# A change to a kernel

A Trainium2 kernel in raw Bass. Each change is traced through the code before it is run; then its result is given, and at the end why.

## The inputs

The reference program's inputs, by name, type and shape:

~~~text
x: float32 [50000, 128]
src: int32 [12500]
dst: int32 [12500]
edge_attr_64: float32 [12500, 64]
edge_weight: float32 [12500]
L1_gnn_Wg: float32 [128, 64]
L1_gnn_Wi: float32 [128, 128]
L1_gnn_bi: float32 [128]
L1_gnn_Wj: float32 [128, 128]
L1_gnn_bj: float32 [128]
L1_gnn_Wv: float32 [128, 128]
L1_gnn_bv: float32 [128]
L1_gnn_gate: float32 [128]
L1_gnn_res_W1: float32 [3, 128, 128]
L1_gnn_res_b1: float32 [3, 128]
L1_gnn_res_W2: float32 [3, 128, 128]
L1_gnn_res_b2: float32 [3, 128]
~~~

## The kernel

This version passes the check below. Parts that the changes do not touch are left out, as marked.

~~~python
import math
from contextlib import ExitStack
import concourse.bass as bass
from concourse import mybir
ALU = mybir.AluOpType
ACT = mybir.ActivationFunctionType
F32 = mybir.dt.float32
BF16 = mybir.dt.bfloat16
I32 = mybir.dt.int32
P = 128
TPG = 4
GW = TPG * P
DIG = 256
CHAINS = 5
BANKS = 8
# ... lines 16 to 19 left out
def gnn_kernel(nc, x, src, dst, attr, weight, Wg, Wi, bi, Wj, bj, Wv, bv, gate, W1, b1, W2, b2, out):
    N, F = x.shape
# ... lines 22 to 24 left out
    ET = -(-E // GW) * TPG
    EP = ET * P
    EG = ET // TPG
    FULLT, TAIL = E // P, E % P
    NG = -(-N // GW)
    ZROW = EP
    PW = 4 + R
    def dram(name, shape, dt):
        return nc.dram_tensor(name, shape, dt, kind="Internal").ap()
    ptr_table = dram("ptr_table", (2 * P * DIG, 1), I32)
# ... lines 35 to 37 left out
    with ExitStack() as ctx:
        def sb(name, shape, dt=F32):
            return ctx.enter_context(nc.sbuf_tensor(name, shape, dt))
        def sem(name):
            return ctx.enter_context(nc.semaphore(name))
        bank = ctx.enter_context(nc.psum_tensor("bank", [P, 8, GW], F32))
        ident = sb("ident", [P, P])
# ... lines 45 to 52 left out
        def carve_s(shape, dt=F32):
# ... lines 54 to 58 left out
        below = carve_s([P, P])
# ... lines 60 to 63 left out
        earlier = carve_s([P, P])
        ones = carve_s([P, P])
        hi_no = carve_s([P, 2])
        w_nat = carve_s([P, len(order), P])
# ... lines 68 to 77 left out
        G = sb("G", [P, EP])
        rows_nat = carve_s([P, 2, P], I32)
        w_rows = carve_s([P, P])
        rows_f = carve_s([P, 4, P])
        rows_i = carve_s([P, 2, P], I32)
        e_cols = carve_s([P, 5, ET])
        meta = sb("meta", [P, ET, 4])
        out_idx = sb("out_idx", [P, ET], I32)
        src_rows = row_buf[:].bitcast(I32)
        payload = masks[:, 0:ET * PW].rearrange("p (t w) -> p t w", w=PW)
        payload_i = masks[:].bitcast(I32)[:, 0:ET * PW].rearrange("p (t w) -> p t w", w=PW)
# ... lines 89 to 94 left out
        oh_hi, oh_lo = ([[carve(DIG // 2, BF16) for _ in range(TPG)] for _ in range(2)] for _ in range(2))
        hi_row = [carve(GW, I32) for _ in range(2)]
        oh_hiT = [[carve(GW) for _ in range(2)] for _ in range(2)]
        acc_a, acc_b = carve(TPG), carve(TPG)
        cum = [carve(2 * DIG) for _ in range(2)]
        hist, incl, base, ptr_f = (carve(2 * DIG) for _ in range(4))
        zeros = carve(DIG)
        offs = carve(2)
        ptr_i = carve(2 * DIG, I32)
        digits = carve(DIG // 2, BF16)
        dst_idx, pos_idx = carve(ET, I32), carve(ET, I32)
        pos = carve(ET)
# ... lines 107 to 122 left out
        attr_in, attrT = ([carve_e(2 * P) for _ in range(2)] for _ in range(2))
        near_space = edge_space[:, at_e[0] - 8 * P:at_e[0]]
        srcT, same_next, near_f, near_junk = (near_space[:, q * P:(q + 1) * P] for q in range(4))
# ... lines 126 to 132 stand in the diff
        stats_x = [sb(f"stats{i}", [P, TPG, 6])[:] for i in range(2)]
        stats_y = [X1[c][:, 0:6 * TPG].rearrange("p (j w) -> p j w", w=6) for c in range(CHAINS)]
        mv = [sb(f"mv{c}", [P, 2, TPG, 2]) for c in range(CHAINS)]
# ... lines 136 to 143 left out
        pads_set, rows_loaded, row_bcast = sem("pads_set"), sem("rows_loaded"), sem("row_bcast")
        pads_attr, attr_loaded = sem("pads_attr"), sem("attr_loaded")
        rows_split, cols_psum, cols_ready = sem("rows_split"), sem("cols_psum"), sem("cols_ready")
        idx_ready = sem("idx_ready")
        onehot_ready, hist_added = sem("onehot_ready"), sem("hist_added")
        scan_ready, offs_psum, ptr_ready, ptr_stored = sem("scan_ready"), sem("offs_psum"), sem("ptr_ready"), sem("ptr_stored")
        tile_onehots, onehotT_ready = sem("tile_onehots"), sem("onehotT_ready")
        cum_copied, cum_added, place_psum, place_read = sem("cum_copied"), sem("cum_added"), sem("place_psum"), sem("place_read")
        pos_ready, ptr_gathered, payload_set, scattered = sem("pos_ready"), sem("ptr_gathered"), sem("payload_set"), sem("scattered")
        meta_loaded, meta_split, near_psum, near_ready = sem("meta_loaded"), sem("meta_split"), sem("near_psum"), sem("near_ready")
        srcT_stored, srow_loaded, masks_ready = sem("srcT_stored"), sem("srow_loaded"), sem("masks_ready")
        zero_stored = sem("zero_stored")
        QS = 6
        gathered = [sem(f"gathered{q}") for q in range(QS)]
        near_read, seg_in, seg_mm, seg_taken = sem("near_read"), sem("seg_in"), sem("seg_mm"), sem("seg_taken")
        ends_loaded, fix_psum, fix_ready, fixed = sem("ends_loaded"), sem("fix_psum"), sem("fix_ready"), sem("fixed")
# ... lines 160 to 165 stand in the diff
              ("v", "stats", "mean", "var", "rstd", "turn", "x1", "xT", "exp_s", "s", "lin", "exp", "log", "sp",
               "attrT", "attr_copied", "g", "msg", "ends", "ends_taken")}
        act_done, dve_done, pe_done, pool_done = ([sem(f"{e}_done{c}") for c in range(CHAINS)] for e in ("act", "dve", "pe", "pool"))
        dve_front, pool_front = ([sem(f"{e}_front{c}") for c in range(CHAINS)] for e in ("dve", "pool"))
        dve_tail, turned, normed = ([sem(f"{e}{c}") for c in range(CHAINS)] for e in ("dve_tail", "turned", "normed"))
        edge_v = sem("edge_v")
# ... lines 172 to 175 left out
        GROUPS = NG + EG
# ... lines 177 to 198 left out
        WINDOW = 57.85
        GAP = WINDOW / CHAINS
        DUE = {"load": 23.15, "stats 1": 35.17, "mean 1": 38.59, "var 1": 39.95, "rstd 1": 40.19, "x1": 45.11, "xT": 46.58,
# ... lines 202 to 204 left out
               ("max", 3): 65.27, ("lin", 3): 66.08, ("exp", 4): 67.55, ("ln", 4): 68.19, ("max", 4): 69.28, ("lin", 4): 70.18,
               ("exp", 5): 72.39, ("cap", 5): 73.64, ("ln", 5): 74.13, ("max", 5): 74.91, ("lin", 5): 75.77, ("exp", 6): 77.55,
               ("ln", 6): 78.19, ("max", 6): 79.22, ("lin", 6): 80.42, ("exp", 7): 81.69, ("cap", 7): 82.84, ("ln", 7): 83.44,
               ("max", 7): 84.22, "y": 85.02, "add": 87.80, "stats 2": 89.06, "mean 2": 90.45, "var 2": 91.0, "rstd 2": 91.2, "turn": 93.0,
               "norm": 94.0, "store": 107.50, ("move out", 0): 110.00, ("move out", 1): 112.90, ("move out", 2): 115.80, ("move out", 3): 118.70, "v": 34.47, "u0": 52.9}
        def in_turn(node_ops, edge_ops):
            placed = [(DUE[op] + i * GAP, op, i) for op in node_ops for i in range(GROUPS)] + edge_ops
            return sorted(placed, key=lambda q: q[0])
        def norm_on_act(i):
            return True
        def of_group(i):
            return ("node" if i < NG else "edge"), i // CHAINS, i % CHAINS
        MOVE_PACE = 1.72
        LANDED = 4.5
        LATER = {"mask": -1.9, "seg in": -1.2, "take": 2.2, "total": 3.2, "fix": 6.5, "fix add": 1.7, "fix move": 2.4, "next round": 6.0,
                 "msg xT": 8.0, "msg lin": 8.0, "attrT": -6.0, "msg v": -7.5, "msg stats": 0.7, "msg mean": 1.9, "msg var": 2.5, "msg rstd": 2.8,
                 "msg turn": 4.6, "msg x1": 5.0, "attr": -8.0, "source rows": 1.0, "mask again": 6.9, "attr copy": 1.6, "msg exp s": 1.8,
                 "msg ln s": 2.4, "msg exp": 4.1, "msg ln": 4.7, "msg max": 5.5, "msg g": 6.3, "msg gate": 7.6, "msg ends": 7.7, "ends taken": 1.6, "sources": 4.0}
        MSG_GAP = 11.57
# ... lines 224 to 236 stand in the diff
            for b in range(BANKS):
                ends = [ready] + [max(ready, end) for _, end, _ in spans[b]]
                starts = [start for start, _, _ in spans[b]] + [math.inf]
                found.append(next((t, b) for t, end in zip(ends, starts) if t + lasts <= end))
            t, b = min(found)
            spans[b].append((t, t + lasts, (job, arg)))
            spans[b].sort()
            bank_of[job, arg] = b
            on_pe.append((t, job, arg))
            return t, b
        def plan_moves(what, start):
            for t in range(ET):
                on_pool.append((start + t * MOVE_PACE, "move", (what, t)))
            return [start + ((g + 1) * TPG) * MOVE_PACE + LANDED for g in range(EG)]
        def plan_sums(k, ready):
# ... lines 252 to 259 left out
            on_sp.append((t + LATER["total"] + 0.2, "ends", k))
            t, b = take_bank(t + LATER["fix"], LATER["fix add"] + 0.5, "fix", k)
# ... lines 262 to 269 stand in the diff
        on_dve.append((near_t + 1.9, "near", None))
        on_sp.append((near_t + 3.0, "near", None))
# ... lines 272 to 275 left out
        for k in range(2):
            next_start = plan_sums(k + 1, plan_moves(k, next_start))
        landed = plan_moves(2, next_start)
        t_x = 0.0
        for m in range(EG):
            t_x, _ = take_bank(max(landed[m] + LATER["msg xT"], t_x + MSG_GAP), LATER["msg exp s"] + 0.8, "msg xT", m)
            t_a, _ = take_bank(t_x + LATER["attrT"], LATER["attr copy"] + 0.6, "attrT", m)
            t_u, _ = take_bank(t_x + LATER["msg lin"], LATER["msg gate"] + 0.8, "msg lin", m)
            t_e, _ = take_bank(t_u + LATER["msg ends"], LATER["ends taken"] + 0.5, "msg ends", m)
            t_v = t_x + LATER["msg v"]
            on_dve.append((t_v, "msg v", m))
            for op in ("msg stats", "msg mean", "msg var", "msg turn", "mask again"):
                on_dve.append((t_v + LATER[op], op, m))
# ... lines 289 to 301 left out
        t, _ = take_bank(t_e + 3.0, 2.4, "ends T", None)
        on_act.append((t + 1.6, "ends copy", None))
        on_sp.append((t + 2.4, "ends", 3))
        t, _ = take_bank(t + 3.5, 2.4, "fix", 3)
# ... lines 306 to 316 left out
        def y_of(use, c, of):
            return Y[(use * CHAINS + c) % 2] if of == "node" else masks[:, (use * CHAINS + c - NG) * GW:(use * CHAINS + c - NG + 1) * GW]
# ... lines 319 to 342 stand in the diff
            with nc.allow_non_contiguous_dma(reason="small columns"):
                for at_c, v in [(C_GATE, gate), (C_I, bi)] + [(C_1 + k, b1[k]) for k in range(RES)] + [(C_2 + k, b2[k]) for k in range(RES)]:
# ... lines 345 to 351 left out
            sp.dma_start(src_rows[:, 0:E], src.rearrange("(o e) -> o e", o=1).to_broadcast([P, E])).then_inc(row_bcast, 16)
            sp.dma_start(payload[:, 0:FULLT, 4:PW], attr[0:FULLT * P].rearrange("(t p) f -> p t f", p=P)).then_inc(attr_loaded, 16)
            sp.dma_start(payload[0:TAIL, FULLT, 4:PW], attr[FULLT * P:E]).then_inc(attr_loaded, 16)
            sp.wait_ge(consts, 1)
            for k in range(3):
                sp.dma_start(totals[k][ZROW:ZROW + 1, :], zero_row).then_inc(zero_stored, 16)
# ... lines 358 to 365 stand in the diff
                    of, use, c = of_group(i)
                    if i > 1:
                        sp.wait_ge(dve_front[(i - 2) % CHAINS], after(DVE_FRONT, (i - 2) // CHAINS, "x1"))
                    Xc = X[i % 2].rearrange("p (j f) -> p j f", f=F)
                    if of == "node":
                        sp.dma_start(Xc, x[bass.ds(node_row(i), GW), :].rearrange("(p j) f -> p j f", j=TPG)).then_inc(x_arrived[c], 16)
# ... lines 372 to 375 left out
                elif op == "store":
                    i = arg
                    of, use, c = of_group(i)
                    if of == "node":
                        sp.wait_ge(normed[c], use + 1)
                        if i == NG - 1:
# ... lines 382 to 387 stand in the diff
                        sp.dma_start(meta[:], sorted_rows.rearrange("(t p) w -> p t w", p=P)[:, :, 0:4]).then_inc(meta_loaded, 16)
                elif op == "near":
# ... lines 390 to 423 left out
        def _(pool):
            exact = dict(allow_small_or_imprecise_dtypes=True)
            pool.iota(col_minus_row[:], [[1, P]], base=0, channel_multiplier=-1, **exact).then_inc(iotas, 1)
            pool.iota(row_no[:], [[0, P]], base=0, channel_multiplier=1, **exact).then_inc(iotas, 1)
            pool.iota(digits, [[1, DIG]], base=0, channel_multiplier=0, **exact).then_inc(iotas, 1)
            pool.iota(hi_no[:], [[P, 2]], base=0, channel_multiplier=1, **exact).then_inc(iotas, 1)
            pool.iota(rows_nat[:, 0, :], [[1, P]], base=N - E, channel_multiplier=P).then_inc(pads_set, 1)
            pool.memset(rows_nat[:, 1, :], 0).then_inc(pads_set, 1)
            pool.memset(w_rows[:], 0.0).then_inc(pads_set, 1)
# ... lines 433 to 450 stand in the diff
                q = TURN[what] * EG + t // TPG
# ... lines 452 to 458 stand in the diff
                                            bass.IndirectOffsetOnAxis(ap=meta_i[:, t, 1:2], axis=0)).then_inc(done, 16)
                elif what == "sources":
                    if t % TPG == 0:
                        pool.wait_ge(masks_again, t // TPG + 1)
                    pool.indirect_dma_start(row_buf[:, tile(t)], None, x,
                                            bass.IndirectOffsetOnAxis(ap=meta_i[:, t, 0:1], axis=0)).then_inc(done, 16)
# ... lines 465 to 504 left out
                    pool.tensor_tensor(msg_rs, msg_ve, minus_half[:], ALU.pow).then_inc(ms["rstd"], 1)
# ... lines 506 to 510 left out
        def _(act):
# ... lines 512 to 517 left out
            act.wait_ge(wT_psum, 1)
            act.copy(wT[:, 0:TPG, :], bank[:, 0, :].rearrange("p (j f) -> p j f", f=P)).then_inc(wT_ready, 1)
# ... lines 520 to 532 stand in the diff
                    act.wait_ge(pe_done[c], after(PE_STEPS, use, "xT"))
                    act.activation(EL[c], bank[:, bank_of[arg, "xT"], :], ACT.Exp).then_inc(act_done[c], 1)
# ... lines 535 to 558 left out
                elif op == "norm":
# ... lines 560 to 564 left out
                    for j in range(TPG):
                        last = act.activation(Yc[:, tile(j)], Yc[:, tile(j)], ACT.Identity, bias=shift[c][:, j:j + 1], scale=rs[c][:, 1, j:j + 1])
                    last.then_inc(normed[c], 1)
                elif op == "msg x1":
                    act.wait_ge(ms["turn"], arg + 1)
                    for j in range(TPG):
# ... lines 571 to 576 stand in the diff
                    act.copy(G[:, four(g)], bank[:, bank_of["seg", arg], :]).then_inc(seg_taken, 1)
                elif op == "attr copy":
                    m = arg
                    act.wait_ge(ms["attrT"], m + 1)
# ... lines 581 to 605 left out
        def _(pe):
# ... lines 607 to 610 left out
            for i in range(2):
                mm = pe.transpose(bank[:, 3, i * P:(i + 1) * P], wg_nat[:, i, :], ident[:])
            mm.then_inc(wT_psum, 1)
            pe.wait_ge(rows_split, 1)
            pe.wait_ge(wT_ready, 4)
# ... lines 616 to 654 stand in the diff
            def add_column_bias(b, at_b, start):
                pe.matmul(bank[:, b, :].rearrange("p (j f) -> p j f", f=P), bias3[:, at_b, :],
                          ones_bf[0:3, :].unsqueeze(1).to_broadcast([3, TPG, P]), start=start, stop=False, skip_group_check=True)
            def wait_free(who):
                job, arg = tenant_before.get(who, (None, None))
                if job is None:
                    return
                if isinstance(job, int):
                    of, use, c = of_group(job)
                    if arg == "xT":
                        pe.wait_ge(act_done[c], after(ACT_STEPS, use, "exp s"))
                    elif arg == "y":
                        pe.wait_ge(dve_tail[c], after(DVE_TAIL, use, "add"))
                    else:
# ... lines 669 to 674 stand in the diff
                    pe.wait_ge(fix_ready, arg + 1)
                elif job == "msg xT":
                    pe.wait_ge(ms["exp_s"], arg + 1)
                elif job == "attrT":
                    pe.wait_ge(ms["attr_copied"], arg + 1)
                elif job == "msg lin":
                    pe.wait_ge(ms["msg"], arg + 1)
                elif job == "msg ends":
# ... lines 683 to 690 stand in the diff
                    pe.wait_ge(dve_front[c], after(DVE_FRONT, use, "x1"))
                    wait_free((arg, "xT"))
                    for j in range(TPG):
                        mm = pe.transpose(bank[:, bank_of[arg, "xT"], tile(j)], X1[c][:, tile(j)], ident[:])
                    mm.then_inc(pe_done[c], 1)
# ... lines 696 to 702 left out
                elif op == "y":
# ... lines 704 to 708 left out
                    for j in range(TPG):
                        pe.matmul(bank[:, b, tile(j)], S[c][:, tile(j)], gate_diag[:], start=False, stop=False, skip_group_check=True)
                        mm = pe.matmul(bank[:, b, tile(j)], EL[c][:, tile(j)], wT[:, 2, :], start=False, stop=True, skip_group_check=True)
# ... lines 712 to 723 left out
                elif op == "u0":
                    of, use, c = of_group(arg)
                    if of == "edge":
# ... lines 727 to 730 left out
                        for j in range(TPG):
# ... lines 732 to 737 stand in the diff
                    pe.wait_ge(meta_split, 1)
                    pe.matmul(bank[:, b, P:P + ET], shift_up[:], src_s[:, 0:ET], start=True, stop=False, skip_group_check=True)
                    pe.matmul(bank[:, b, P:P + ET], wrap[:], src_s[:, 1:ET + 1], start=False, stop=True, skip_group_check=True)
                    pe.transpose(bank[0:ET, b, 0:P], src_s[:, 0:ET], ident[:]).then_inc(near_psum, 1)
                elif op == "seg":
# ... lines 743 to 750 left out
                    for j in range(TPG):
                        mm = pe.matmul(bank[:, b, tile(j)], masks[:, tile(g * TPG + j)], (G if k else row_buf)[:, tile(g * TPG + j)],
# ... lines 753 to 813 left out
        def _(dve):
            links = [0]
            def link(ins):
                links[0] += 1
                ins.then_inc(link_sem, 1)
                dve.wait_ge(link_sem, links[0])
# ... lines 820 to 839 left out
            for part in range(3):
                last = dve.tensor_copy(bpart[:, part, :, :], brow)
# ... lines 842 to 850 left out
            dve.tensor_copy(rows_f[:, 1:3, :], rows_i[:, :, :]).then_inc(rows_split, 1)
            dve.wait_ge(cols_psum, 1)
# ... lines 853 to 927 stand in the diff
                return last
            def row_means(to, of):
                for j in range(TPG):
                    last = dve.bn_aggr(to[:, j, :], of[:, j, :])
                return last
            def normalise(to, rows, mean, rstd):
                for j in range(TPG):
                    last = dve.tensor_scalar(to[:, tile(j)], rows[:, tile(j)], mean[:, j, 0:1], rstd[:, j:j + 1], ALU.subtract, ALU.mult)
                return last
            def near():
# ... lines 938 to 946 left out
                link(dve.scalar_tensor_tensor(out=near_junk[0:ET, :], in0=srcT[0:ET, :], scalar=srcT[0:ET, 0:1], in1=ones[0:ET, :],
                                              op0=ALU.is_equal, op1=ALU.mult, accum_out=first_count[0:ET, :]))
# ... lines 949 to 954 stand in the diff
                    if of == "edge":
                        e = arg - NG
                        dve.wait_ge(x_arrived[c], (use + 1) * 16)
                        wait_gathered(dve, TURN["sources"], e)
# ... lines 959 to 1017 left out
                elif op[0] == "max":
# ... lines 1019 to 1022 left out
                    if k in CAPPED:
                        dve.scalar_tensor_tensor(out=to, in0=bank[:, site_bank(arg, k), :], scalar=cols[:, SITE_COL[k]:SITE_COL[k] + 1], in1=EL[c],
                                                 op0=ALU.add, op1=ALU.max).then_inc(dve_done[c], 1)
# ... lines 1026 to 1031 stand in the diff
                elif op == "near":
                    near()
# ... lines 1034 to 1037 left out
                elif op == "mask":
                    g = arg
                    for j in range(TPG):
                        t = g * TPG + j
                        last = dve.tensor_scalar(masks[:, tile(t)], G[:, tile(t)], src_s[:, t:t + 1], meta[:, t, 3:4], ALU.is_equal, ALU.mult)
# ... lines 1043 to 1067 left out
                    dve.tensor_scalar(msg_ve, msg_mv[:, :, 1], EPS / 4, None, ALU.add).then_inc(ms["var"], 1)
# ... lines 1069 to 1084 left out
                    dve.tensor_tensor(G[:, four(m)], bank[:, bank_of["msg lin", m], :], G[:, four(m)], ALU.mult).then_inc(ms["msg"], 1)
# ... lines 1086 to 1102 left out
~~~

## The check

Each version is built for the chip and then run in the instruction-level simulator with its race detector on. The run must end, and the outputs must be finite and agree with the reference within bounds. A version can fail by a data race, a semaphore race, a deadlock, NaN or inf, wrong values, a read of memory that it has not written, or a refusal by the build. The simulator fills memory that was never written with NaN and refuses most reads of bytes that still belong to an earlier tile. The race detector takes semaphore waits and drains, with what follows from them, as order. Queue order serves between TensorE's matmuls and transposes, except in the row-tile case below; on another engine it does not order a compute instruction's write after an earlier compute instruction's read, whatever the distance. It also counts as data races, when nothing orders them, two engines on one PSUM bank and 32-partition quadrant, reads included; two matmuls from different row tiles of one tiling mode into one bank and quadrant; and two Pool instructions in which different Q7 cores both read or both write the same 16 partitions, the cores being counted from each operand's start partition. A wait on an engine's compute instruction covers its earlier compute instructions. Most reads of SBUF or PSUM bytes last written under another tensor's name are refused, padding included.

## Change 1, to the kernel above

~~~diff
--- before.py
+++ after.py
@@ -126,7 +126,8 @@
         first_count = near_space[:, 4 * P:4 * P + 1]
         X1, S, EL = ([sb(f"{q}{c}", [P, GW])[:] for c in range(CHAINS)] for q in ("X1_", "S", "EL"))
         X, Y = ([sb(f"{q}{i}", [P, GW])[:] for i in range(2)] for q in ("X", "Y"))
-        junk, same = ([X1[j][:, a:b] for j in range(TPG)] for a, b in ((0, DIG), (DIG, DIG + P)))
+        junk = [w_nat.rearrange("p a b -> p (a b)")[:, j * DIG:(j + 1) * DIG] for j in range(TPG)]
+        same = [rows_f[:, j, :] for j in range(TPG)]
         zeros_w = carve_s([P, P])
         zeros_r = carve_s([P, GW])
         tick = sb("tick", [P, 1])
@@ -160,6 +161,7 @@
         tot_stored = sem("tot_stored")
         src_again, masks_again = [sem(f"src_again{q}") for q in range(2)], sem("masks_again")
         ends_T, ends_copied, first_back, edge_sums = sem("ends_T"), sem("ends_copied"), sem("first_back"), sem("edge_sums")
+        offs_read = sem("offs_read")
         link_sem, hi_split, places_added = sem("link"), sem("hi_split"), sem("places_added")
         srcT_ready, wg_zeroed = sem("srcT_ready"), sem("wg_zeroed")
         ms = {k: sem(f"msg_{k}") for k in
@@ -224,13 +226,19 @@
         on_sp, on_pool, on_act, on_pe, on_dve = [], [], [], [], []
         LAST = ("max", NSTEP - 1)
         TENANCIES = [("xT", "xT", "exp s")] + [(k, ("lin", k - 1), ("max", k)) for k in range(2, NSTEP - 1, 2)] + [("y", "y", "add")]
+        RANK_PACE, HIST_PACE = 10.4, 3.0
+        T_HIST = 24.0
+        T_SCAN = T_HIST + EG * HIST_PACE + 4.0
+        T_RANK = T_SCAN + 14.0
+        T_RANKED = T_RANK + EG * RANK_PACE + 14.0
         spans = [[] for _ in range(BANKS)]
-        bank_of, tenant_before = {}, {}
-        for i in range(GROUPS):
-            spans[i % CHAINS].append((DUE["lin", 0] + i * GAP, DUE[LAST] + i * GAP + 0.8, (i, "u")))
-            bank_of[i, "u"] = i % CHAINS
-        for start, end, who in sorted((DUE[first] + i * GAP, DUE[last] + i * GAP + 0.8, (i, q)) for i in range(GROUPS) for q, first, last in TENANCIES):
-            bank_of[who] = min(range(CHAINS, BANKS), key=lambda b: spans[b][-1][1] if spans[b] else 0.0)
+        spans[0].append((0.0, T_RANKED, ("counts", None)))
+        bank_of, tenant_before = {("counts", None): 0}, {}
+        for start, end, who in sorted((DUE[first] + i * GAP, DUE[last] + i * GAP + 0.8, (i, q))
+                                      for i in range(GROUPS) for q, first, last in TENANCIES + [("u", ("lin", 0), LAST)]):
+            ends = [spans[b][-1][1] if spans[b] else 0.0 for b in range(BANKS)]
+            idle = [b for b in range(BANKS) if ends[b] <= start]
+            bank_of[who] = max(idle, key=lambda b: ends[b]) if idle else min(range(BANKS), key=lambda b: ends[b])
             spans[bank_of[who]].append((start, end, who))
         def take_bank(ready, lasts, job, arg):
             found = []
@@ -262,8 +270,33 @@
             on_dve.append((t + LATER["fix add"], "fix", k))
             on_pool.append((t + LATER["fix move"], "fix move", k))
             return t + LATER["next round"]
-        plan_moves("sort", 24.0)
-        meta_due = 24.0 + ET * MOVE_PACE + LANDED + 3.0
+        for g in range(EG):
+            on_dve.append((T_HIST + g * HIST_PACE, "count hot", g))
+            on_pe.append((T_HIST + g * HIST_PACE + 1.5, "count", g))
+        on_dve.append((T_SCAN, "scan", None))
+        t, _ = take_bank(T_SCAN + 2.0, 4.0, "offsets", None)
+        on_dve.append((T_SCAN + 4.5, "table", None))
+        on_sp.append((T_SCAN + 9.0, "table", None))
+        on_pe.append((T_SCAN + 9.0, "base", None))
+        for g in range(EG):
+            t_g = T_RANK + g * RANK_PACE
+            on_dve.append((t_g, "row hot", g))
+            for j in range(TPG):
+                t = g * TPG + j
+                t_t = t_g + j * RANK_PACE / TPG
+                on_pool.append((t_g - 8.0 + j * RANK_PACE / TPG if g else T_SCAN + 11.0 + j * 1.3, "move", ("ptr", t)))
+                on_act.append((t_t + 1.6, "cum copy", t))
+                on_dve.append((t_t + 1.7, "tile hot", t))
+                on_pe.append((t_t + 2.6, "cum", t))
+                if j % 2 == 0:
+                    t_p, b = take_bank(t_t + 2.7, RANK_PACE / TPG + 4.0, "place", (g, j // 2))
+                else:
+                    on_pe.append((max(t_t + 2.7, t_p + 0.01), "place more", (g, j // 2)))
+                on_dve.append((max(t_t + 2.7, t_p) + 2.0, "rank", t))
+            on_dve.append((max(t_t + 2.7, t_p) + 3.0, "pos", g))
+            for j in range(TPG):
+                on_pool.append((t_t + 8.0 + j * RANK_PACE / TPG, "move", ("sort", g * TPG + j)))
+        meta_due = T_RANKED + LANDED + 8.0
         on_sp.append((meta_due - 3.0, "meta", None))
         on_dve.append((meta_due, "near source", None))
         near_t, _ = take_bank(meta_due + 0.8, 3.0, "near", None)
@@ -319,24 +352,11 @@
         def wait_gathered(eng, turn, g):
             q = turn * EG + g
             eng.wait_ge(gathered[q % QS], 16 * TPG * (q // QS + 1))
-        TURN = {"targets": 0, 0: 1, 1: 2, 2: 3, "sources": 4}
-        def over_groups(eng, body, peel=True):
-            if peel:
-                body(0)
-            with eng.Fori(int(peel), EG) as g:
-                body(g)
-        assert EG % 2
-        def by_twos(eng, first, end, body):
-            assert (end - first) % 2 == 0
-            with eng.Fori(0, (end - first) // 2) as pair:
-                for i in range(2):
-                    body(pair * 2 + (first + i), (first + i) % 2)
+        TURN = {"ptr": 0, "targets": 1, 0: 2, 1: 3, 2: 4, "sources": 5}
         def four(g):
             return slice(g * GW, (g + 1) * GW)
         def tile(t):
             return slice(t * P, (t + 1) * P)
-        def later(value):
-            return not (isinstance(value, int) and value == 0)
         block = ctx.enter_context(nc.Block())
         @block.sync
         def _(sp):
@@ -358,8 +378,6 @@
             sp.wait_ge(bias_parts, 1)
             for part in range(3):
                 sp.dma_start(bias3[part:part + 1, :, :], bpart[:, part, :, :]).then_inc(bias_ready, 16)
-            sp.wait_ge(ptr_ready, 1)
-            sp.dma_start(ptr_table.rearrange("(c p l) o -> p c (l o)", c=2, l=DIG), ptr_i.rearrange("p (c l) -> p c l", c=2)).then_inc(ptr_stored, 16)
             for _, op, arg in in_turn(["load", "store"], on_sp):
                 if op == "load":
                     i = arg
@@ -382,6 +400,9 @@
                             sp.wait_ge(out_stored[(i - 1) % CHAINS], 16 * ((i - 1) // CHAINS + 1))
                         sp.dma_start(out[bass.ds(node_row(i), GW), :].rearrange("(p j) f -> p j f", j=TPG),
                                      Y[i % 2].rearrange("p (j f) -> p j f", f=F)).then_inc(out_stored[c], 16)
+                elif op == "table":
+                    sp.wait_ge(ptr_ready, 1)
+                    sp.dma_start(ptr_table.rearrange("(c p l) o -> p c (l o)", c=2, l=DIG), ptr_i.rearrange("p (c l) -> p c l", c=2)).then_inc(ptr_stored, 16)
                 elif op == "meta":
                     sp.wait_ge(scattered, 16 * ET)
                     with nc.allow_non_contiguous_dma(reason="four words of each row"):
@@ -433,18 +454,14 @@
             pool.iota(src_rows[:, E:EP], [[1, EP - E]], base=N, channel_multiplier=0).then_inc(pads_set, 1)
             pool.memset(payload[:, FULLT:ET, :], 0.0).then_inc(pads_set, 1)
             pool.memset(minus_half[:], -0.5).then_inc(iotas, 1)
-            pool.wait_ge(ptr_stored, 16)
-            pool.wait_ge(idx_ready, 1)
-            pool.wait_ge(attr_loaded, 32)
-            for t in range(ET):
-                pool.indirect_dma_start(payload_i[:, t, 2:3], None, ptr_table,
-                                        bass.IndirectOffsetOnAxis(ap=dst_idx[:, t:t + 1], axis=0)).then_inc(ptr_gathered, 16)
-            pool.wait_ge(ptr_gathered, 16 * ET)
-            pool.wait_ge(pos_ready, 1)
-            pool.wait_ge(payload_set, 1)
-            pool.wait_ge(zero_stored, 48)
             def move(what, t):
                 if what == "sort":
+                    if t == 0:
+                        pool.wait_ge(payload_set, 1)
+                        pool.wait_ge(zero_stored, 48)
+                    if t % TPG == 0:
+                        wait_gathered(pool, TURN["ptr"], t // TPG)
+                        pool.wait_ge(pos_ready, t // TPG + 1)
                     pool.indirect_dma_start(sorted_rows, bass.IndirectOffsetOnAxis(ap=pos_idx[:, t:t + 1], axis=0),
                                             payload[:, t, :], None).then_inc(scattered, 16)
                     return
@@ -452,7 +469,14 @@
                 done = gathered[q % QS]
                 if t % TPG == 0 and q >= QS:
                     pool.wait_ge(done, 16 * TPG * (q // QS))
-                if what == "targets":
+                if what == "ptr":
+                    if t == 0:
+                        pool.wait_ge(ptr_stored, 16)
+                        pool.wait_ge(idx_ready, 1)
+                        pool.wait_ge(attr_loaded, 32)
+                    pool.indirect_dma_start(payload_i[:, t, 2:3], None, ptr_table,
+                                            bass.IndirectOffsetOnAxis(ap=dst_idx[:, t:t + 1], axis=0)).then_inc(done, 16)
+                elif what == "targets":
                     if t == 0:
                         pool.wait_ge(meta_loaded, 16)
                     pool.indirect_dma_start(row_buf[:, tile(t)], None, x,
@@ -520,13 +544,6 @@
             act.copy(wT[:, TPG:2 * TPG, :], bank[:, 1, :].rearrange("p (j f) -> p j f", f=P)).then_inc(wT_ready, 1)
             act.copy(wT[:, 2 * TPG, :], bank[:, 2, 0:P]).then_inc(wT_ready, 1)
             act.copy(wgT[:], bank[:, 3, 0:2 * P].rearrange("p (i f) -> p i f", f=P)).then_inc(wT_ready, 1)
-            def copy_counts(g):
-                for j in range(TPG):
-                    act.wait_ge(cum_added, g * TPG + j + 1)
-                    if later(g) or j > 1:
-                        act.wait_ge(place_psum, g * TPG + j - 1)
-                    act.copy(cum[j % 2], bank[:, 0, :]).then_inc(cum_copied, 1)
-            over_groups(act, copy_counts)
             for _, op, arg in in_turn(ACT_STEPS + ["norm"], on_act):
                 if op == "exp s":
                     of, use, c = of_group(arg)
@@ -571,6 +588,11 @@
                         Gj = G[:, tile(arg * TPG + j)]
                         last = act.activation(Gj, Gj, ACT.Identity, bias=msg_shift[:, j:j + 1], scale=msg_rs[:, j:j + 1])
                     last.then_inc(ms["x1"], 1)
+                elif op == "cum copy":
+                    act.wait_ge(cum_added, arg + 1)
+                    if arg > 1:
+                        act.wait_ge(place_psum, arg - 1)
+                    act.copy(cum[arg % 2], bank[:, bank_of["counts", None], :]).then_inc(cum_copied, 1)
                 elif op == "take":
                     k, g = arg
                     act.wait_ge(seg_mm, k * EG + g + 1)
@@ -616,39 +638,6 @@
             for q in range(4):
                 pe.transpose(bank[:, 4, q * P:(q + 1) * P], rows_f[:, q, :], ident[:])
             pe.transpose(bank[:, 5, 0:P], w_rows[:], ident[:]).then_inc(cols_psum, 1)
-            pe.matmul(bank[:, 0, :], zeros_w[:], zeros_r[:], start=True, stop=False, skip_group_check=True)
-            def count_edges(g, s):
-                for j in range(TPG):
-                    pe.wait_ge(onehot_ready, g * TPG + j + 1)
-                    for c in range(2):
-                        mm = pe.matmul(bank[:, 0, c * DIG:(c + 1) * DIG], oh_hi[s][j][:, c * P:(c + 1) * P], oh_lo[s][j],
-                                       start=False, stop=True, skip_group_check=True)
-                    mm.then_inc(hist_added, 1)
-            count_edges(0, 0)
-            by_twos(pe, 1, EG, count_edges)
-            pe.wait_ge(scan_ready, 1)
-            pe.matmul(bank[:, 1, 0:1], below[:], incl[:, DIG - 1:DIG], start=True, stop=True)
-            pe.matmul(bank[:, 1, 1:2], below[:], incl[:, 2 * DIG - 1:2 * DIG], start=True, stop=False)
-            pe.matmul(bank[:, 1, 1:2], ones[:], incl[:, DIG - 1:DIG], start=False, stop=True).then_inc(offs_psum, 1)
-            pe.wait_ge(ptr_ready, 1)
-            pe.matmul(bank[:, 0, :], ident[:], base, start=True, stop=False, skip_group_check=True).then_inc(cum_added, 1)
-            def place_products(g, s):
-                pe.wait_ge(onehotT_ready, g + 1)
-                for j in range(TPG):
-                    pe.wait_ge(cum_copied, g * TPG + j + 1)
-                    pe.wait_ge(tile_onehots, g * TPG + j + 1)
-                    for c in range(2):
-                        mm = pe.matmul(bank[:, 0, c * DIG:(c + 1) * DIG], oh_hi[s][j][:, c * P:(c + 1) * P], oh_lo[s][j],
-                                       start=False, stop=True, skip_group_check=True)
-                    mm.then_inc(cum_added, 1)
-                    if later(g):
-                        pe.wait_ge(place_read, g * TPG + (j + 1 - TPG))
-                    for c in range(2):
-                        mm = pe.matmul(bank[:, 2 + j, 0:DIG], oh_hiT[s][c][:, j * P:(j + 1) * P], cum[j % 2][:, c * DIG:(c + 1) * DIG],
-                                       start=(c == 0), stop=(c == 1))
-                    mm.then_inc(place_psum, 1)
-            place_products(0, 0)
-            by_twos(pe, 1, EG, place_products)
             def add_row_bias(b, at_b):
                 pe.matmul(bank[:, b, :].rearrange("p (j f) -> p j f", f=P), ones_bf[0:3, :],
                           bias3[:, at_b, :].unsqueeze(1).to_broadcast([3, TPG, P]), start=True, stop=False, skip_group_check=True)
@@ -669,6 +658,12 @@
                         pe.wait_ge(dve_done[c], after(DVE_STEPS, use, LAST if arg == "u" else ("max", arg)))
                 elif job == "seg":
                     pe.wait_ge(seg_taken, arg[0] * EG + arg[1] + 1)
+                elif job == "counts":
+                    pe.wait_ge(cum_copied, ET)
+                elif job == "offsets":
+                    pe.wait_ge(offs_read, 1)
+                elif job == "place":
+                    pe.wait_ge(place_read, arg[0] * TPG + arg[1] * 2 + 2)
                 elif job == "near":
                     pe.wait_ge(near_read, 1)
                 elif job == "fix":
@@ -683,8 +678,10 @@
                     pe.wait_ge(ms["ends_taken"], arg + 1)
                 elif job == "ends T":
                     pe.wait_ge(ends_copied, 1)
+            pe.wait_ge(idx_ready, 1)
             pe.wait_ge(bias_ready, 48)
-            pe.wait_ge(place_read, ET)
+            b = bank_of["counts", None]
+            pe.matmul(bank[:, b, :], zeros_w[:], zeros_r[:], start=True, stop=False, skip_group_check=True)
             for _, op, arg in in_turn(PE_STEPS + ["u0"], on_pe):
                 if op == "xT":
                     of, use, c = of_group(arg)
@@ -732,6 +729,44 @@
                             mm = pe.matmul(bank[:, bank_of[arg, "u"], tile(j)], G[:, tile(e * TPG + j)], masks[:, tile(e * TPG + j)],
                                            start=False, stop=True, skip_group_check=True)
                         mm.then_inc(edge_sums, 1)
+                elif op == "count":
+                    b = bank_of["counts", None]
+                    for j in range(TPG):
+                        pe.wait_ge(onehot_ready, arg * TPG + j + 1)
+                        for c in range(2):
+                            mm = pe.matmul(bank[:, b, c * DIG:(c + 1) * DIG], oh_hi[arg % 2][j][:, c * P:(c + 1) * P], oh_lo[arg % 2][j],
+                                           start=False, stop=True, skip_group_check=True)
+                        mm.then_inc(hist_added, 1)
+                elif op == "offsets":
+                    b = bank_of["offsets", None]
+                    wait_free(("offsets", None))
+                    pe.wait_ge(scan_ready, 1)
+                    pe.matmul(bank[:, b, 0:1], below[:], incl[:, DIG - 1:DIG], start=True, stop=True, skip_group_check=True)
+                    pe.matmul(bank[:, b, 1:2], below[:], incl[:, 2 * DIG - 1:2 * DIG], start=True, stop=False, skip_group_check=True)
+                    pe.matmul(bank[:, b, 1:2], ones[:], incl[:, DIG - 1:DIG], start=False, stop=True, skip_group_check=True).then_inc(offs_psum, 1)
+                elif op == "base":
+                    pe.wait_ge(ptr_ready, 1)
+                    pe.matmul(bank[:, bank_of["counts", None], :], ident[:], base, start=True, stop=False, skip_group_check=True).then_inc(cum_added, 1)
+                elif op == "cum":
+                    g, j = arg // TPG, arg % TPG
+                    pe.wait_ge(cum_copied, arg + 1)
+                    pe.wait_ge(tile_onehots, arg + 1)
+                    for c in range(2):
+                        mm = pe.matmul(bank[:, bank_of["counts", None], c * DIG:(c + 1) * DIG], oh_hi[g % 2][j][:, c * P:(c + 1) * P], oh_lo[g % 2][j],
+                                       start=False, stop=True, skip_group_check=True)
+                    mm.then_inc(cum_added, 1)
+                elif op in ("place", "place more"):
+                    g, half = arg
+                    j = half * 2 + (op == "place more")
+                    b = bank_of["place", arg]
+                    if op == "place":
+                        wait_free(("place", arg))
+                    pe.wait_ge(onehotT_ready, g + 1)
+                    pe.wait_ge(cum_copied, g * TPG + j + 1)
+                    for c in range(2):
+                        mm = pe.matmul(bank[:, b, j % 2 * DIG:(j % 2 + 1) * DIG], oh_hiT[g % 2][c][:, j * P:(j + 1) * P], cum[j % 2][:, c * DIG:(c + 1) * DIG],
+                                       start=(c == 0), stop=(c == 1), skip_group_check=True)
+                    mm.then_inc(place_psum, 1)
                 elif op == "near":
                     b = bank_of["near", None]
                     wait_free(("near", None))
@@ -853,75 +888,12 @@
             dve.tensor_copy(e_cols[:, 0:4, :], bank[:, 4, :].rearrange("p (q t) -> p q t", q=4)[:, :, 0:ET])
             link(dve.tensor_copy(e_cols[:, 4, :], bank[:, 5, 0:ET]))
             dve.tensor_copy(dst_idx, e_cols[:, 3, :]).then_inc(idx_ready, 1)
-            def count_onehots(g, s):
-                if not isinstance(g, int):
-                    dve.wait_ge(hist_added, (g - 1) * TPG)
-                for j in range(TPG):
-                    t = bass.ds(g * TPG + j, 1)
-                    dve.tensor_scalar(oh_hi[s][j], digits, e_cols[:, 1, t], None, ALU.is_equal)
-                    dve.tensor_scalar(oh_lo[s][j], digits, e_cols[:, 2, t], None, ALU.is_equal).then_inc(onehot_ready, 1)
-            count_onehots(0, 0)
-            count_onehots(1, 1)
-            by_twos(dve, 2, EG - 1, count_onehots)
-            dve.wait_ge(hist_added, (EG - 2) * TPG)
-            count_onehots(EG - 1, 0)
             dve.memset(zeros, 0.0)
-            dve.wait_ge(hist_added, ET)
-            link(dve.tensor_copy(hist, bank[:, 0, :]))
-            for c in range(2):
-                w = slice(c * DIG, (c + 1) * DIG)
-                last = dve.tensor_tensor_scan(incl[:, w], hist[:, w], zeros, 0.0, ALU.add, ALU.add)
-            last.then_inc(scan_ready, 1)
-            dve.wait_ge(offs_psum, 1)
-            link(dve.tensor_copy(offs, bank[:, 1, 0:2]))
-            for c in range(2):
-                w = slice(c * DIG, (c + 1) * DIG)
-                dve.scalar_tensor_tensor(out=base[:, w], in0=incl[:, w], scalar=offs[:, c:c + 1], in1=hist[:, w], op0=ALU.add, op1=ALU.subtract)
-                link(dve.tensor_scalar(ptr_f[:, w], incl[:, w], offs[:, c:c + 1], float(-1 - ZROW), ALU.add, ALU.add))
-            link(dve.tensor_scalar(hist, hist, 1.0, None, ALU.min))
-            link(dve.tensor_tensor(ptr_f, ptr_f, hist, ALU.mult))
-            dve.tensor_scalar(ptr_i, ptr_f, float(ZROW), None, ALU.add).then_inc(ptr_ready, 1)
             dve.wait_ge(attr_loaded, 32)
+            dve.tensor_copy(payload[:, :, 0], e_cols[:, 0, :])
             dve.wait_ge(idx_ready, 1)
-            dve.tensor_copy(payload[:, :, 0], e_cols[:, 0, :])
             dve.tensor_copy(payload_i[:, :, 1], dst_idx)
             dve.tensor_copy(payload[:, :, 3], e_cols[:, 4, :]).then_inc(payload_set, 1)
-            dve.wait_ge(row_bcast, 16)
-            def place_onehots(g, s):
-                chunk = bass.ds(g * GW, GW)
-                if later(g) and not (isinstance(g, int) and g == 1):
-                    dve.wait_ge(place_psum, (g - 1) * TPG)
-                dve.tensor_scalar(hi_row[s], src_rows[:, chunk], 8, None, ALU.logical_shift_right).then_inc(hi_split, 1)
-                dve.wait_ge(hi_split, g + 1)
-                for c in range(2):
-                    ins = dve.tensor_scalar(oh_hiT[s][c], hi_row[s], hi_no[:, c:c + 1], None, ALU.is_equal)
-                ins.then_inc(onehotT_ready, 1)
-            def tile_onehot(g, s, j):
-                t = bass.ds(g * TPG + j, 1)
-                dve.tensor_scalar(oh_hi[s][j], digits, e_cols[:, 1, t], None, ALU.is_equal)
-                dve.tensor_scalar(oh_lo[s][j], digits, e_cols[:, 2, t], None, ALU.is_equal).then_inc(tile_onehots, 1)
-            def read_places(g, s, ahead=True):
-                if ahead:
-                    place_onehots(g + 1, 1 - s)
-                for j in range(TPG):
-                    dve.scalar_tensor_tensor(out=same[j], in0=src_rows[:, bass.ds(g * GW + j * P, P)], scalar=e_cols[:, 0, bass.ds(g * TPG + j, 1)],
-                                             in1=earlier[:], op0=ALU.is_equal, op1=ALU.mult, accum_out=acc_b[:, j:j + 1])
-                    dve.wait_ge(place_psum, g * TPG + j + 1)
-                    dve.tensor_tensor_reduce(junk[j], bank[:, 2 + j, 0:DIG], oh_lo[s][j], 1.0, 0.0, ALU.mult, ALU.add,
-                                             acc_a[:, j:j + 1]).then_inc(place_read, 1)
-                    if ahead:
-                        tile_onehot(g + 1, 1 - s, j)
-                dve.wait_ge(place_read, g * TPG + TPG)
-                dve.tensor_tensor(pos[:, bass.ds(g * TPG, TPG)], acc_a, acc_b, ALU.add).then_inc(places_added, 1)
-                dve.wait_ge(places_added, g + 1)
-            place_onehots(0, 0)
-            for j in range(TPG):
-                tile_onehot(0, 0, j)
-            read_places(0, 0)
-            by_twos(dve, 1, EG - 2, read_places)
-            read_places(EG - 2, 1)
-            read_places(EG - 1, 0, ahead=False)
-            dve.tensor_copy(pos_idx, pos).then_inc(pos_ready, 1)
             def row_stats(to, rows):
                 for j in range(TPG):
                     last = dve.bn_stats(to[:, j, :], rows[:, tile(j)])
@@ -949,6 +921,10 @@
                 link(dve.scalar_tensor_tensor(out=near_f[0:ET, 0:1], in0=row_no[0:ET, 0:1], scalar=float(P), in1=first_count[0:ET, :],
                                               op0=ALU.mult, op1=ALU.add))
                 link(dve.tensor_scalar(fix_idx[0:ET, :], near_f[0:ET, 0:1], -1.0, None, ALU.add))
+            def tile_onehots_of(t):
+                g, j = t // TPG, t % TPG
+                dve.tensor_scalar(oh_hi[g % 2][j], digits, e_cols[:, 1, t:t + 1], None, ALU.is_equal)
+                return dve.tensor_scalar(oh_lo[g % 2][j], digits, e_cols[:, 2, t:t + 1], None, ALU.is_equal)
             for _, op, arg in in_turn(["v"] + DVE_FRONT + DVE_STEPS + DVE_TAIL + ["turn", "norm"], on_dve):
                 if op == "v":
                     of, use, c = of_group(arg)
@@ -1026,6 +1002,61 @@
                     else:
                         dve.scalar_tensor_tensor(out=to, in0=EL[c], scalar=LN_CAP, in1=bank[:, site_bank(arg, k), :],
                                                  op0=ALU.min, op1=ALU.max).then_inc(dve_done[c], 1)
+                elif op == "count hot":
+                    if arg > 1:
+                        dve.wait_ge(hist_added, (arg - 1) * TPG)
+                    for j in range(TPG):
+                        tile_onehots_of(arg * TPG + j).then_inc(onehot_ready, 1)
+                elif op == "scan":
+                    dve.wait_ge(hist_added, ET)
+                    link(dve.tensor_copy(hist, bank[:, bank_of["counts", None], :]))
+                    for c in range(2):
+                        w = slice(c * DIG, (c + 1) * DIG)
+                        last = dve.tensor_tensor_scan(incl[:, w], hist[:, w], zeros, 0.0, ALU.add, ALU.add)
+                    last.then_inc(scan_ready, 1)
+                elif op == "table":
+                    dve.wait_ge(offs_psum, 1)
+                    dve.tensor_copy(offs, bank[:, bank_of["offsets", None], 0:2]).then_inc(offs_read, 1)
+                    dve.wait_ge(offs_read, 1)
+                    for c in range(2):
+                        w = slice(c * DIG, (c + 1) * DIG)
+                        dve.scalar_tensor_tensor(out=base[:, w], in0=incl[:, w], scalar=offs[:, c:c + 1], in1=hist[:, w], op0=ALU.add, op1=ALU.subtract)
+                        link(dve.tensor_scalar(ptr_f[:, w], incl[:, w], offs[:, c:c + 1], float(-1 - ZROW), ALU.add, ALU.add))
+                    link(dve.tensor_scalar(hist, hist, 1.0, None, ALU.min))
+                    link(dve.tensor_tensor(ptr_f, ptr_f, hist, ALU.mult))
+                    dve.tensor_scalar(ptr_i, ptr_f, float(ZROW), None, ALU.add).then_inc(ptr_ready, 1)
+                elif op == "row hot":
+                    g = arg
+                    if g == 0:
+                        dve.wait_ge(row_bcast, 16)
+                    if g > 1:
+                        dve.wait_ge(place_psum, (g - 1) * TPG)
+                    dve.tensor_scalar(hi_row[g % 2], src_rows[:, four(g)], 8, None, ALU.logical_shift_right).then_inc(hi_split, 1)
+                    dve.wait_ge(hi_split, g + 1)
+                    for c in range(2):
+                        last = dve.tensor_scalar(oh_hiT[g % 2][c], hi_row[g % 2], hi_no[:, c:c + 1], None, ALU.is_equal)
+                    last.then_inc(onehotT_ready, 1)
+                elif op == "tile hot":
+                    if arg < 2 * TPG:
+                        dve.wait_ge(hist_added, ET)
+                    else:
+                        dve.wait_ge(cum_added, arg - 2 * TPG + 2)
+                    tile_onehots_of(arg).then_inc(tile_onehots, 1)
+                elif op == "rank":
+                    g, j = arg // TPG, arg % TPG
+                    if g:
+                        dve.wait_ge(places_added, g)
+                    dve.scalar_tensor_tensor(out=same[j], in0=src_rows[:, tile(arg)], scalar=e_cols[:, 0, arg:arg + 1],
+                                             in1=earlier[:], op0=ALU.is_equal, op1=ALU.mult, accum_out=acc_b[:, j:j + 1])
+                    dve.wait_ge(place_psum, arg + 1)
+                    dve.tensor_tensor_reduce(junk[j], bank[:, bank_of["place", (g, j // 2)], j % 2 * DIG:(j % 2 + 1) * DIG], oh_lo[g % 2][j],
+                                             1.0, 0.0, ALU.mult, ALU.add, acc_a[:, j:j + 1]).then_inc(place_read, 1)
+                elif op == "pos":
+                    g = arg
+                    dve.wait_ge(place_read, (g + 1) * TPG)
+                    dve.tensor_tensor(pos[:, g * TPG:(g + 1) * TPG], acc_a, acc_b, ALU.add).then_inc(places_added, 1)
+                    dve.wait_ge(places_added, g + 1)
+                    dve.tensor_copy(pos_idx[:, g * TPG:(g + 1) * TPG], pos[:, g * TPG:(g + 1) * TPG]).then_inc(pos_ready, 1)
                 elif op == "near source":
                     dve.wait_ge(meta_loaded, 16)
                     dve.tensor_copy(src_s[:, 0:ET], meta[:, :, 0]).then_inc(meta_split, 1)
~~~

### Trace

1. The diff, in order.
 - `junk` moves from `X1` into `w_nat` (4 × 256 columns) and `same` moves into `rows_f[:, j, :]`.
 - The semaphore `offs_read` is new.
 - The bank plan pins ("counts", None) to bank 0 until `T_RANKED`. All node tenancies, "u" included, share the 8 banks.
 - Counting, scan, offsets, table, ranking and ptr gathers become timed entries in the five queues. "place" takes one bank per two tiles.
 - `TURN` gains "ptr": 0, and the `Fori` helpers go.
 - SP stores the table inside its loop.
 - Pool gathers ptr through `gathered`, and scatter waits per group on `pos_ready`.
 - ACT copies counts in "cum copy". The PE blocks become ops, and `wait_free` learns "counts", "offsets" and "place".
 - The DVE blocks become ops, and `pos_idx` is written per group.

2. Does `junk` fit? `wT` holds 2·TPG+1 = 9 blocks, so `w_nat` should have 9·128 = 1152 columns against 1024 needed. `rows_f` is [P, 4, P], so `same[3]` fits. The earlier readers of both are PE transposes. `cols_psum` on a later PE transpose covers the `rows_f` ones, and DVE waits for it. The placing of `carve_s` is left out. Both are outputs only, so no unwritten byte is read through them.

3. Counting. "count hot" g > 1 waits `hist_added` ≥ (g−1)·4, so for g = 2 it waits for 4, meaning group 0's matmuls have read slot 0. PE waits `onehot_ready` ≥ 4g+j+1. The zeroing matmul starts the bank, and the adds use start=False. Before it, PE waits `idx_ready`, and `wT_ready` ≥ 4 covers ACT's reads of banks 0 to 3. This is ordered.

4. Scan and table. DVE reads bank 0 after `hist_added` ≥ ET. The next PE write there is "base", after `ptr_ready`, which comes after the linked read. `offs` is read after `offs_read` ≥ 1, and a new tenant of the offsets bank waits for the same semaphore. Nothing is open here.

5. The running counts. `cum_added` is 1 after "base". Copy 0 waits for 1, and "cum" 0 waits `cum_copied` ≥ 1 and `tile_onehots` ≥ 1, then makes it 2. Copy 1 waits for 2. At t = 5, copy 5 waits for 6, and "cum" 5 waits for 6 copies. At the last tile, copy ET−1 waits for ET. Bank 0 alternates strictly between PE and ACT. `cum[t % 2]` is rewritten after `place_psum` ≥ t−1, so place t−2 has completed its read.

6. Reuse of one-hots. "tile hot" t ≥ 8 waits `cum_added` ≥ t−6, so "cum" t−8 has read `oh_hi` and `oh_lo`. DVE's own earlier read of `oh_lo` in rank t−8 is another reader. "pos" of group g−2 waits `place_read` ≥ (g−1)·4 on DVE. That stands ahead of group g's tile ops unless a place slips far, so this is ordered on the usual plan. "row hot" g waits `place_psum` ≥ (g−1)·4, and PE reached those matmuls through `onehotT_ready`. The reads of `hi_row` are thereby covered as well.

7. The place bank. Tiles j and j+1 now share it: `bank_of["place", (g, j // 2)]`, columns `j % 2 * DIG` onward. Formerly each had its own bank 2 + j. What holds PE's second write off DVE's first read? "place" 0 writes columns 0:256 and makes `place_psum` 1. Rank 0 waits `place_psum` ≥ 1 and reads columns 0:256 with `tensor_tensor_reduce`, incrementing `place_read`. "place more" 1 calls no `wait_free`. It waits only `onehotT_ready` ≥ 1 and `cum_copied` ≥ 2, then writes columns 256:512 of the same bank, all 128 partitions.

8. Could another chain imply that rank 0 is over? `cum_copied` ≥ 2 needs `cum_added` ≥ 2, so "cum" 0, which needs "tile hot" 0. PE also passes "cum" 1 at T_RANK + 5.2, ahead of "place more" at +5.3 or later. It waits `tile_onehots` ≥ 2, so "tile hot" 1 at T_RANK + 2.6 + 1.7 = +4.3. Rank 0 stands at max(+2.7, t_p) + 2.0, no earlier than +4.7, so it is queued after "tile hot" 1. Neither wait reaches rank 0. If `take_bank` delays t_p, "place more" sits at t_p + 0.01 or soon after while rank 0 sits at t_p + 2.0, which loosens it further.

9. Middle trip, g = 2, half = 1: tiles 10 and 11. "place more" waits `onehotT_ready` ≥ 3 and `cum_copied` ≥ 12. Copy 11 waits `place_psum` ≥ 10, a PE count. Rank 10 waits `place_psum` ≥ 11. `place_read` ≥ 11 is asked by nobody before tile 11's matmul. The last group has the same waits. An interleaved node op on PE might wait on a later DVE instruction in some pair, but it would have to fall in that narrow gap for every one of the 2·EG pairs.

10. Disjoint columns do not help. The Trainium skill's PSUM page says that TensorE writing and VectorE reading one bank and quadrant collide at any address, and the check counts that as a data race. The start=True of "place more" clears only written-bits, and tile j's sum is already finished, so values would be right apart from the collision.

11. Does a hang come first? "cum" t+2 needs copy t+2, which needs `place_psum` ≥ t+1, so place t must precede it on PE: t_p < t_t + 7.8. With bank 0 pinned and node tenancies on eight banks a long delay is conceivable, but `DUE` is partly left out and the search takes the earliest gap. A hang is possible, not shown.

12. The rest. Ptr gathers take q = g, and q ≥ 6 waits for the earlier use of its semaphore. The scatter waits for the group's ptr gathers, `pos_ready` ≥ g+1 and `payload_set`. `payload[:, :, 0]` reads `e_cols` after the link. These close.

13. Weighing. The unordered pair of step 7 recurs in every half group and depends on no unseen wait, while the hang of step 11 needs a particular plan. The forecast is a data race: DVE's rank read of tile j against PE's "place more" write of tile j+1 in one PSUM bank.

Verdict before the run: it fails with a data race (chance of passing: 7 in 100).

### Result

The version failed with a data race.

~~~text
PsumBankConflict: PSUM bank conflict (core 0): PE WRITE(bank) and the earlier DVE READ(bank) both use PSUM bank 7, partitions 0-31, and nothing orders them: the earlier instruction is DVE instruction #449 and engine PE is only synchronized with DVE instructions through #447.
Prior Instruction I-18049 : DVE TENSOR_TENSOR_REDUCE wait:S[place_psum]>=1 out=[dt.float32@masks_set+7698:[[12800, 128], [1, 256]], dt.float32@G_set+5120:[[12800, 128], [1, 1]]] in=[dt.float32@bank_set+3584:[[4096, 128], [1, 256]], dt.bfloat16@G_set+2048:[[25600, 128], [1, 256]], 0, 1] isa_opcode=174 verify=True op_name=TENSOR_TENSOR_REDUCE rd1_en=True subdim=0 shape=CustomDveShape.TTSS imm2=0.0 row=1 perf_max=0 stateful=False 
Current Instruction I-10756 :  PE Matmult wait:S[cum_copied]>=2 out=[dt.float32@bank_set+3840:[[4096, 128], [1, 256]]] in=[dt.float32@G_set+5640:[[12800, 128], [1, 256]], dt.float32@G_set+3200:[[12800, 128], [1, 128]]] start_tensor_calc=True stop_tensor_calc=False tile_size=(128, 128) tile_position=(0, 0) 
~~~

## Trying a fix

Step 7 found this fault. DVE instruction #449 is rank 0's `tensor_tensor_reduce` at `bank_set+3584`, bank 7's first half. PE's matmul at 3840, behind `cum_copied` at 2, is "place more", ordered only through DVE #447. Ranking a pair after both products cures it and keeps the shared bank.

~~~diff
--- before.py
+++ after.py
@@ -279,4 +279,5 @@
         on_sp.append((T_SCAN + 9.0, "table", None))
         on_pe.append((T_SCAN + 9.0, "base", None))
+        t_m = T_RANK
         for g in range(EG):
             t_g = T_RANK + g * RANK_PACE
@@ -290,8 +291,10 @@
                 on_pe.append((t_t + 2.6, "cum", t))
                 if j % 2 == 0:
-                    t_p, b = take_bank(t_t + 2.7, RANK_PACE / TPG + 4.0, "place", (g, j // 2))
+                    t_p, b = take_bank(max(t_t + 2.7, t_m + 1.7), 2 * RANK_PACE / TPG, "place", (g, j // 2))
                 else:
-                    on_pe.append((max(t_t + 2.7, t_p + 0.01), "place more", (g, j // 2)))
-                on_dve.append((max(t_t + 2.7, t_p) + 2.0, "rank", t))
+                    t_m = max(t_t + 2.7, t_p + 0.01)
+                    on_pe.append((t_m, "place more", (g, j // 2)))
+                    on_dve.append((t_m + 1.4, "rank", t - 1))
+                    on_dve.append((t_m + 1.8, "rank", t))
             on_dve.append((max(t_t + 2.7, t_p) + 3.0, "pos", g))
             for j in range(TPG):
@@ -1049,5 +1052,5 @@
                     dve.scalar_tensor_tensor(out=same[j], in0=src_rows[:, tile(arg)], scalar=e_cols[:, 0, arg:arg + 1],
                                              in1=earlier[:], op0=ALU.is_equal, op1=ALU.mult, accum_out=acc_b[:, j:j + 1])
-                    dve.wait_ge(place_psum, arg + 1)
+                    dve.wait_ge(place_psum, g * TPG + j // 2 * 2 + 2)
                     dve.tensor_tensor_reduce(junk[j], bank[:, bank_of["place", (g, j // 2)], j % 2 * DIG:(j % 2 + 1) * DIG], oh_lo[g % 2][j],
                                              1.0, 0.0, ALU.mult, ALU.add, acc_a[:, j:j + 1]).then_inc(place_read, 1)
~~~

Both ranks of a pair now wait for both products, and the bank's next tenant already waits for both reads. Ranks stand after "place more" in the plan, the later one at most 4.4 into a 5.2 tenancy, and the next pair starts behind it, so `pos` precedes the next group's ranks. The changed tenancy length shifts the bank plan; a deadlock there, or a second race that the first one hid, remains the chief risk. Chance of passing: 66 in 100.

The patched version deadlocked.

~~~text
DeadlockException: Deadlock detected!
simulate(): machine quiescent with 15 timeline(s) still parked — deadlock:
  Core 0: PE waits for SP, SP waits for DVE, DVE waits for ACT, ACT waits for PE.
  Core 0: PE is stuck at I-16067 (EventSemaphore, just before kernel.py:732): first_back (Sem161) is 0 and must be >= 16. SP I-775 (DMACopy, kernel.py:446) would add 16, but comes 29 inst
~~~

### A second try, on top of the first

The bank conflict is gone. A second fault that it hid now shows: a cycle PE, SP, DVE, ACT, PE. PE is stuck on `first_back`, 0 of 16, just before line 732, the matmuls of an edge group's "u0"; SP's adding DMACopy I-775 comes later in SP's queue, where the message is cut. The message's G pitch of 12800 gives ET = 100 and EG = 25. The old `meta_due` was 24 + 172 + 4.5 + 3 = 203.5. The change makes `T_RANKED` 391 and `meta_due` 403.5, while each edge op stays at `DUE[op] + i * GAP`. Sums and messages moved 200 later, so "u0" likely precedes the work behind `first_back`. A repair must restore that distance. Shifting all of `DUE` keeps node, edge and "move out" offsets aligned; holding edge groups alone could miss left-out uses.

~~~diff
--- before.py
+++ after.py
@@ -232,4 +232,6 @@
         T_RANK = T_SCAN + 14.0
         T_RANKED = T_RANK + EG * RANK_PACE + 14.0
+        HOLD = T_RANKED + 5.0 - (24.0 + ET * MOVE_PACE) + 3 * GAP
+        DUE = {op: due + HOLD for op, due in DUE.items()}
         spans = [[] for _ in range(BANKS)]
         spans[0].append((0.0, T_RANKED, ("counts", None)))
~~~

`HOLD` is 200 plus three group gaps, about 235, so edge groups again stand behind the message work with some room beyond the old plan. Ranking ends at 391 and node groups start near 258, so the two still interleave. The table is used by both the bank spans and `in_turn`, and is shifted before either. Risks are a left-out time that does not come from `DUE`, and message tenancies delayed by the shared banks beyond the added room. Chance of passing: 60 in 100.

The patched version passed the check.

The run confirms both patches together, not on a chip. They cure both faults. Given up: PE writes the odd product before DVE reads the even one, and node work, from about 258, no longer interleaves with counting, scan or about the first half of the ranking. The 200 rested on a guess at left-out lines; the extra `3 * GAP` was not tested alone. "the next pair starts behind it" does not hold where a place is delayed: the next pair's floor, `t_m + 1.7`, precedes the later rank's `t_m + 1.8`.

## Why change 1 failed

The rule that decides the first fault comes from the check and the PSUM page of the Trainium skill: a TensorE write and a VectorE read may not share a bank and quadrant at once, even in disjoint columns.

In the earlier kernel tile j had bank `2 + j`, and `pe.wait_ge(place_read, g * TPG + (j + 1 - TPG))` guarded its reuse.

The second fault has another rule. Each queue runs in its listed order, so an op that waits must not stand, in its own queue, ahead of an op on which its wait depends, directly or through other queues. The change moved `meta_due` with `T_RANKED` and left the edge groups' times where they were. Before it, `meta_due` started from 24.0. That the shift of `DUE` ends the deadlock bears this out; the full chain behind `first_back` likely runs through left-out lines.

A chip would be harmed if the write and the read overlap: the page reports `PSUM_COLLISION` and colliding reads that return wrong data. Not run on one.

The trace in hindsight. The forecast was right, by the real cause. Steps 7 and 8 decided it, and they hold.

Step 13's "recurs in every half group" goes beyond the run, which shows one pair; step 9 had left room for interleaved waits. Step 2's width of `w_nat` and step 11's plan rested on left-out lines.

Step 11 asked whether a hang comes first. The race was reported first, and a hang did show once the race was mended, but at another place: the first try's run stopped at `first_back`, not at a delayed place. The trace did not weigh the later `meta_due` against the edge groups' times. The patched version keeps the dependence of `cum` t+2 on place t, and it ran to the end.

To carry over. When two results are packed into one PSUM bank, check that waits order the second matmul and the reader of the first, in one direction or the other, since disjoint columns do not separate TensorE from VectorE. When a planned stage moves later, check that no op that waits for it is left, in its own queue, ahead of work on which that stage depends.
